# A change to a kernel

A Trainium2 kernel in raw Bass. Each change is traced through the code before it is run; then its result is given, and at the end why.

## The inputs

From the reference program:

~~~python
kernel_name = 'mk_gnn_preln_d4_gnn_r8_1c03f0'
~~~

The reference program's inputs, by name, type and shape:

~~~text
x: float32 [12500, 64]
src: int32 [200000]
dst: int32 [200000]
edge_attr_32: float32 [200000, 32]
edge_type_16: int32 [200000]
L0_gnn_weight: float32 [16, 64, 64]
L0_gnn_h_bias: float32 [64]
L0_gnn_loop_weight: float32 [64, 64]
L1_gnn_W: float32 [64, 128]
L1_gnn_b: float32 [64]
L2_gnn_W1: float32 [160, 128]
L2_gnn_b1: float32 [128]
L2_gnn_W2: float32 [128, 64]
L2_gnn_b2: float32 [64]
L2_gnn_Wn: float32 [64, 64]
L2_gnn_bn: float32 [64]
L3_gnn_u: float32 [256, 64]
L3_gnn_W1: float32 [96, 128]
L3_gnn_b1: float32 [128]
L3_gnn_W2: float32 [192, 64]
L3_gnn_b2: float32 [64]
~~~

## The kernel

This version passes the check below. Parts that the changes do not touch are left out, as marked.

~~~python
from contextlib import ExitStack
import concourse.bass as bass
from concourse import mybir
F32 = mybir.dt.float32
BF16 = mybir.dt.bfloat16
I32 = mybir.dt.int32
ALU = mybir.AluOpType
ACT = mybir.ActivationFunctionType
AX = mybir.AxisListType
DVE_ENGINE = mybir.EngineType.DVE
SP_ENGINE = mybir.EngineType.SP
ACT_ENGINE = mybir.EngineType.Activation
PE_ENGINE = mybir.EngineType.PE
P = 128
# ... lines 15 to 24 left out
NPAD = NB * BLK
# ... lines 26 to 29 left out
PER = 8
SLOTS = 4
# ... lines 32 to 120 left out
def span_of(group):
    return next(span for end, span in SPANS if group < end)
assert NB % 2 == 0 and GE == 512 and DENSE_1 % PER == 0 and BLK * 9 > DENSE_NODES
def gnn_program(nc, x, src, dst, edge_attr, edge_type, w_rel, b_rel, w_loop, w_sum, b_sum,
# ... lines 125 to 135 left out
    with ExitStack() as ctx:
        def sb(name, shape, dt=F32, scope=ctx):
            return scope.enter_context(nc.sbuf_tensor(name, shape, dt))
# ... lines 139 to 207 left out
def setup(nc, sem, env):
# ... lines 209 to 235 left out
    with ExitStack() as scope:
        def sb(name, shape, dt=F32):
            return scope.enter_context(nc.sbuf_tensor(name, shape, dt))
# ... lines 239 to 272 left out
        sum_ps = scope.enter_context(nc.psum_tensor("sum_ps", [P, 512], F32))
# ... lines 274 to 291 left out
        with nc.Block() as block:
# ... lines 293 to 394 left out
            def _(dve):
# ... lines 396 to 455 left out
                link(nc.vector.tensor_scalar(all_in[:, :], sum_ps[:, 0:1], float(E), None, ALU.is_equal))
                link(nc.vector.scalar_tensor_tensor(out=fast[:, :], in0=sum_ps[:, 1:2], scalar=0.0,
# ... lines 458 to 501 left out
                nc.vector.tensor_copy(schedule[:, 1:NB + 1], sum_ps[0:1, 64:64 + NB]).then_inc(schedule_made, 1)
# ... lines 503 to 505 left out
            def _(pe):
# ... lines 507 to 516 left out
                for n, (to, laid, c) in enumerate(lists):
                    if n >= 4:
                        pe.wait_ge(evacuated, n - 3)
                    if c == 0:
# ... lines 521 to 526 left out
                        if to is rel_dst:
                            pe.wait_ge(span_ready, 1)
                            nc.tensor.matmul(sum_ps[:, 0:2], ones[:, :], in_span[:, :], start=True,
# ... lines 530 to 546 left out
                nc.tensor.matmul(sum_ps[0:1, 64:64 + NB], ready[:, :], ident[0:NB, 0:NB], start=True,
# ... lines 548 to 580 left out
def first_nodes(nc, sem, xs, w0_parts, table, ident, env):
# ... lines 582 to 607 left out
    with ExitStack() as scope:
        def sb(n, shape, dt=F32):
            return scope.enter_context(nc.sbuf_tensor("first_" + n, shape, dt))
        def ps(n, shape):
            return scope.enter_context(nc.psum_tensor("first_" + n, shape, F32))
# ... lines 613 to 625 left out
        own_ps = ps("own_ps", [P, 512])
        ht_ps = ps("ht_ps", [P, 1024])
        row_ps = [ps(f"row_ps{i}", [P, 1024]) for i in range(2)]
# ... lines 629 to 823 left out
def layer_phase(nc, sem, layer, env):
# ... lines 825 to 846 left out
    FIRST = DENSE_1 // PER if dense else EARLY // PER if build else 0
# ... lines 848 to 887 left out
    if layer in (0, 2):
        attr_in = [sem(name + f"attr_in{g}") for g in range(PER)]
    if layer == 0:
        attr_ready = sem(name + "attr_ready")
    if mlp:
        rcv_in = [sem(name + f"rcv_in{g}") for g in range(PER)]
        flipped = sem(name + "flipped")
        flip_ready = sem(name + "flip_ready")
        pre_ready = sem(name + "pre_ready")
        pre_added = sem(name + "pre_added")
        relu_ready = sem(name + "relu_ready")
    if build:
        ones_ready = sem(name + "ones_ready")
        unpack_step = sem(name + "unpack_step")
        unpacked = sem(name + "unpacked")
        keys_turned = sem(name + "keys_turned")
        keys_out = sem(name + "keys_out")
        hot_ready = sem(name + "hot_ready")
        counted = sem(name + "counted")
        checked = sem(name + "checked")
        evacuated = sem(name + "evacuated")
        counts_stored = [sem(name + f"counts_stored{j}") for j in range(2)]
        certified = sem(name + "certified")
        cert_summed = sem(name + "cert_summed")
        control_step = sem(name + "control_step")
        early_w_in = sem(name + "early_w_in")
        early_attr_in = [sem(name + f"early_attr_in{j}") for j in range(2)]
        early_placed = sem(name + "early_placed")
        early_step = sem(name + "early_step")
        early_var = sem(name + "early_var")
        early_std = sem(name + "early_std")
        early_ready = sem(name + "early_ready")
        early_summed = sem(name + "early_summed")
        early_added = sem(name + "early_added")
        early_out = sem(name + "early_out")
        early_final = sem(name + "early_final")
    if dense:
        pair_in = [sem(name + f"pair_in{s}") for s in range(PIECES)]
        piece_in = [sem(name + f"piece_in{j}") for j in range(3)]
        piece_done = sem(name + "piece_done")
        low_copied = sem(name + "low_copied")
        combined = sem(name + "combined")
        frame_added = sem(name + "frame_added")
        low_added = sem(name + "low_added")
    SLOT_PER, SLOT, DONE = 1, 1 + PER - SLOTS, 1 + PER
    block_final = sem(name + "block_final")
    staged = sem(name + "staged")
    if build:
        fold_turned = sem(name + "fold_turned")
        fold_copied = sem(name + "fold_copied")
        folded = sem(name + "folded")
        fold_ready = sem(name + "fold_ready")
    post_ready = sem(name + "post_ready")
    x_posted = sem(name + "x_posted")
    step = sem(name + "step")
    var_ready = sem(name + "var_ready")
    std_ready = sem(name + "std_ready")
    h_ready = sem(name + "h_ready")
    pair_high = sem(name + "pair_high")
    pair_low = sem(name + "pair_low")
    turn_begun = sem(name + "turn_begun")
    turned = sem(name + "turned")
    ht_ready = sem(name + "ht_ready")
    own_ready = sem(name + "own_ready")
    rows_ready = sem(name + "rows_ready")
    rows_copied = sem(name + "rows_copied")
    stored = sem(name + "stored")
    tail_stored = sem(name + "tail_stored")
    zero_ready = sem(name + "zero_ready")
    ht_zeroed = sem(name + "ht_zeroed")
    with ExitStack() as scope:
        def sb(n, shape, dt=F32):
            return scope.enter_context(nc.sbuf_tensor(name + n, shape, dt))
        def ps(n, shape=(P, 512), dt=F32):
            return scope.enter_context(nc.psum_tensor(name + n, list(shape), dt))
        if mlp:
            acc = sb("hidden_acc", [P, ACC_W])
        idx_slot = [sb(f"idx{g}", [P, TILES], I32) for g in range(PER)]
        msg = [sb(f"msg{g}", [P, TILES, 2 * D], F16) if dense else
               sb(f"msg{g}", [P, TILES, width if layer else DEG + 1]) for g in range(PER)]
        sel = [sb(f"sel{j}", [P, TILES, P], F16 if dense else F32) for j in range(SLOTS)]
        attr = [sb(f"attr{j}", [P, TILES * FE]) for j in range(SLOTS)] if layer in (0, 2) else None
        if mlp:
            sum_ps = [ps(f"sum_ps{i}") for i in range(2)]
            window_iota = ps("window_iota")[:, 0:P]
            sel_bf = [sb(f"sel_bf{j}", [P, TILES, P], BF16) for j in range(SLOTS)]
            sel_t = [sb(f"sel_t{i}", [P, TILES * P]) for i in range(2)]
            attr_t = [sb(f"attr_t{i}", [P, P]) for i in range(2)]
            rcv = [sb(f"rcv{j}", [P, H]) for j in range(SLOTS)]
            flip_ps = ps("flip_ps")
            sel_ps = flip_ps[:, 0:TILES * P // 2].bitcast(BF16)
            attr_ps = flip_ps[:, TILES * P // 2:TILES * P // 2 + P]
            pre_ps = [ps(f"pre_ps{i}") for i in range(2)]
        else:
            sum_ps = [ps(f"sum_ps{i}") for i in range(2)]
            window_iota = ps("window_iota")[:, 0:P]
        stage_rows = {0: D, 1: DEG + 1, 2: H, 3: DEG + 1}[layer]
        stage = sb("stage", [P, BLK])
        mean = sb("mean", [P, KW])
        rstd = sb("rstd", [P, KW])
        if not final:
            xc = sb("xc", [P, KW, D])
            sq = sb("sq", [P, KW, D])
            h = sb("h", [P, KW, D])
            own_rows = DEG + 1 if nxt == 2 else D + 1
            ht = sb("ht", [own_rows, BLK])
        pair = sb("pair", [P, KW, 2, D], F16) if paired else None
        rows = sb("rows", [P, KW, D + 2 * H]) if nxt == 2 else None
        zero_rows = sb("zero_rows", [P, H]) if nxt == 2 else None
        post_ps = ps("post_ps")
        own_ps = post_ps
        ht_ps = ps("ht_ps") if mlp else post_ps
        row_ps = [ps(f"row_ps{i}")[:, 0:D + 2 * H] for i in range(2)] if nxt == 2 else None
        out_w = D + 1 if nxt == 2 else D
        stores = 1 if final else 2
        steps = {0: 9, 1: 12, 2: 10, 3: 1}[layer]
        halves = [range(0, 4), range(4, KW)]
        out_blocks = out[0:(NB - 1) * BLK, :].rearrange("(b k p) f -> b p k f", p=P, k=KW)
        if build:
            HOT, STAGES = 3, 2
            low_hot = [sb(f"low_hot{j}", [P, TILES, P], BF16) for j in range(HOT)]
            hot_words = TILES * HOT_W // 2
            hot_room = sb("hot_room", [P, HOT * hot_words])
            frame_hot = [hot_room[:, j * hot_words:(j + 1) * hot_words].bitcast(BF16).rearrange(
                "p (u c) -> p u c", u=TILES) for j in range(HOT)]
            strip_bytes = 2 * HALF_ROWS * STRIP_COLS
            strip = [env["early_room"][:, j * strip_bytes // 4:(j + 1) * strip_bytes // 4].bitcast(F8)
                     for j in range(STAGES)]
            cert = sb("cert", [P, STRIP_COLS])
            direct = sb("direct", [P, 2 * CHECKED])
            found = sb("found", [P, 2])
            cover = sb("cover", [P, -(-LIST_CH // TILES)])
            ones = sb("ones", [P, P])
            last_f = sb("last_f", [P, 1])
            unit_ps = [ps(f"unit_ps{i}", (P, 1024)) for i in range(2)]
            cert_ps, cover_ps = unit_ps[0][:, 0:1], unit_ps[0][:, 1:2]
            def room_of(m, t, dt):
                return strip[m % 2][:, t * 2048:(t + 1) * 2048].bitcast(dt).rearrange("p (c e) -> p c e", c=TILES)
            CHUNKS = [range(c, min(c + TILES, LIST_CH)) for c in range(0, LIST_CH, TILES)]
            CHUNK_EVERY, BEGIN, END = 2, EARLY + 14, NG - 4
            CHUNK_FROM = EARLY + 3
            early_x, rel_key, early_row = env["early_x"], env["rel_key"], env["early_row"]
            ends = [0, RELS * EARLY_NODES, RELS * (EARLY_NODES + D)]
            for words in 2 * [TILES * (DEG + 1)] + 2 * [TILES * P] + 2 * [TILES * FE]:
                ends.append(ends[-1] + words)
            assert ends[-1] <= HOT * hot_words
            in_hot = [hot_room[:, a:b] for a, b in zip(ends, ends[1:])]
            by_rel = in_hot[0][0:DEG + 1, :].rearrange("p (n r) -> p n r", r=RELS)
            early_w = in_hot[1][0:D, :]
            early_msg = [at.rearrange("p (u f) -> p u f", u=TILES) for at in in_hot[2:4]]
            early_sel = [at.rearrange("p (u n) -> p u n", u=TILES) for at in in_hot[4:6]]
            early_attr = in_hot[6:8]
            early_mean = sb("early_mean", [P, TILES])
            early_rstd = sb("early_rstd", [P, TILES])
            early_xc = sb("early_xc", [P, TILES, D])
            early_sq = sb("early_sq", [P, TILES, D])
            early_rest = sb("early_rest", [P, EARLY_NODES])
            early_ps = [unit_ps[j][0:DEG + 1, 0:P] for j in range(2)]
            early_out_ps = unit_ps[0][0:D, 512:512 + EARLY_NODES]
            EARLY_STEPS = 7
            assert EARLY % PER == 0 and P // RELS == SPANS[0][1] and EARLY <= SPANS[0][0]
            assert EARLY + 4 < min(first_step.values())
            chunk_at = {CHUNK_FROM + CHUNK_EVERY * m: m for m in range(len(CHUNKS))}
            assert max(chunk_at) < BEGIN
            weight = [sum(tiles * (3 * width + 11) for width, tiles, _, _ in held) +
                      6 * sum(width for width, _, _, _ in held) + 12 for _, held in UNITS]
            units_before, u, spent = [0], 0, 0
            for q in range(NG):
# ... lines 1056 to 1068 left out
        if dense:
# ... lines 1070 to 1074 left out
            panel_ps = [ps(f"panel_ps{j}") for j in range(2)]
# ... lines 1076 to 1117 left out
        with nc.Block() as block:
# ... lines 1119 to 1148 left out
            def _(sp):
# ... lines 1150 to 1248 left out
                if mlp:
                    for q in range(NG):
                        if q % PER == 0:
                            bases = load_ordered(SP_ENGINE, q)
                        load_attr_group(q)
                        load_rcv_group(q, bases[q % PER])
                    bases = load_bases(SP_ENGINE, 0, first * PER, SLOTS)
                    for g in range(SLOTS):
                        load_attr(NIT, first, g, bases[g])
                    sp.sem_inc(branch_begun, 1)
                last = load_last(sp)
                with sp.Fori(0, load_passes(sp)) as p:
                    with sp.Fori(0, last) as j:
# ... lines 1262 to 1264 left out
                        bases = load_bases(SP_ENGINE, p, i * PER + SLOTS, highest=NPAD) if mlp else [None] * PER
                        following = sp.snap((i + 1) % ITERS)
                        for g in range(PER):
# ... lines 1268 to 1271 left out
                            if g + SLOTS < PER:
                                load_attr(n, i, g + SLOTS, bases[g])
                            else:
                                load_attr(n + 1, following, g + SLOTS - PER, bases[g])
# ... lines 1276 to 1487 left out
            def _(dve):
                nc.vector.tensor_scalar(window_iota, iota[:, :], masked[:, 0:1], None, ALU.add).then_inc(shifted, 1)
# ... lines 1490 to 1516 left out
                def select(n, i, g, span=P):
# ... lines 1518 to 1521 left out
                    nc.vector.tensor_tensor(to[:, :, 0:span], rel.unsqueeze(2).to_broadcast([P, TILES, span]),
                                            window_iota[:, 0:span].unsqueeze(1).to_broadcast([P, TILES, span]),
# ... lines 1524 to 1529 left out
                def select_group(q):
                    select(q // PER, FIRST + q // PER, q % PER, P if mlp else span_of(FIRST * PER + q))
                def add_sums(n, g, base, span=P):
                    dve.wait_ge(summed, n * PER + g + DONE)
                    dve.wait_ge(acc_added, n * PER + g + 2)
                    to = acc[0:sums, bass.ds(base, span)]
                    if dense:
                        nc.vector.tensor_tensor(to, to, sum_ps[g % 2][D:2 * D, 0:span], ALU.add).then_inc(low_added, 1)
                        dve.wait_ge(low_added, n * PER + g + 1)
                    nc.vector.tensor_tensor(to, to, sum_ps[g % 2][0:sums, 0:span], ALU.add).then_inc(acc_added, 1)
                def edges(n, p, i):
                    if mlp:
                        for t in range(PER):
                            add_sender(n, t)
                            select(n + (t + 3) // PER, i + (t + 3) // PER, (t + 3) % PER)
                            if t == 0:
                                bases = load_bases(DVE_ENGINE, p, i * PER)
                            else:
                                add_sums(n, t - 1, bases[t - 1])
                        add_sums(n, PER - 1, bases[PER - 1])
                    else:
                        select(n, i, 0)
                        bases = load_bases(DVE_ENGINE, p, i * PER)
                        for t in range(PER):
                            if t + 1 < PER:
                                select(n, i, t + 1)
                            add_sums(n, t, bases[t])
                    dve.wait_ge(acc_added, (n + 1) * PER + 2)
                def make_early(e):
# ... lines 1559 to 1569 left out
                    nc.vector.tensor_tensor(
                        early_sel[e % 2][:, :, :],
                        rel_key[:, e * TILES:(e + 1) * TILES].unsqueeze(2).to_broadcast([P, TILES, P]),
                        window_iota.unsqueeze(1).to_broadcast([P, TILES, P]), ALU.is_equal).then_inc(early_ready, 1)
# ... lines 1574 to 1635 left out
                def make_hots(k):
# ... lines 1637 to 1641 left out
                    nc.vector.tensor_tensor(
                        low_hot[k % HOT][:, :, :],
                        low_key[:, k * TILES:(k + 1) * TILES].unsqueeze(2).to_broadcast([P, TILES, P]),
                        window_iota.unsqueeze(1).to_broadcast([P, TILES, P]), ALU.is_equal)
# ... lines 1646 to 1720 left out
                        dve.wait_ge(post_ready, m + 1)
                        add = post_ps[:, 0:KW * out_w].rearrange("p (k f) -> p k f", f=out_w)
                        share_b = share[:, bass.ds(b, 1), :].rearrange("p a k -> p (a k)").unsqueeze(2)
                        if nxt == 2:
                            link(nc.vector.tensor_scalar(share_b, add[:, :, D:D + 1], 1.0, None, ALU.max))
                            dve.sem_inc(branch_begun, 1)
                            link(nc.vector.reciprocal(share_b, share_b))
                        if mlp:
                            link(nc.vector.tensor_tensor(sq[:, :, :], add, share_b.to_broadcast([P, KW, D]),
                                                         ALU.mult))
                            add = sq[:, :, :]
                        add_to_x(add[:, :, 0:D])
                        dve.sem_inc(x_posted, 1)
                    if final:
                        return
                    if part == 2:
                        norm_steps(nc, link, xb, mean[:, :], rstd[:, :], xc, sq)
                        dve.sem_inc(var_ready, 1)
                    if part == 4:
                        dve.wait_ge(std_ready, m + 1)
                        link(nc.vector.reciprocal(rstd[:, :], rstd[:, :]))
                        if nxt != 2:
                            dve.wait_ge(stored, 16 * stores * (m + 1))
                        nc.vector.scalar_tensor_tensor(
                            out=h[:, :, :], in0=xc[:, :, :], scalar=0.0,
                            in1=rstd[:, :].unsqueeze(2).to_broadcast([P, KW, D]), op0=ALU.max,
                            op1=ALU.mult).then_inc(h_ready, 1)
                    if part == 6 and paired:
                        dve.wait_ge(pair_high, m + 1)
                        nc.vector.scalar_tensor_tensor(out=pair[:, :, 1, :], in0=h[:, :, :], scalar=HIGH,
                                                       in1=pair[:, :, 0, :], op0=ALU.mult,
                                                       op1=ALU.subtract).then_inc(pair_low, 1)
                    if part == 10 and nxt == 2:
                        dve.wait_ge(rows_copied, (m + 1) * KW + 2)
                        add_to_x(rows[:, :, 0:D])
                        dve.sem_inc(branch_begun, 1)
                    elif part == 10:
                        dve.wait_ge(own_ready, m + 1)
                        add_to_x(own_ps[:, 0:KW * D].rearrange("p (k f) -> p k f", k=KW))
                        dve.sem_inc(branch_begun, 1)
                def node_parts(parts, b, m):
                    for part in parts:
                        node_part(part, b, m)
                def nodes(b, m):
                    dve.wait_ge(stored, 16 * stores * (static_blocks + 1))
                    node_parts(range(PARTS), b, m)
                steps_done = [0]
                def control_link(ins):
                    steps_done[0] += 1
                    ins.then_inc(control_step, 1)
                    dve.wait_ge(control_step, steps_done[0])
                def find_bad_counts():
                    control_link(nc.vector.tensor_reduce(found[:, 0:1], cert[:, :], AX.X, ALU.max))
                    control_link(nc.vector.tensor_reduce(found[:, 1:2], direct[:, :], AX.X, ALU.max))
                    control_link(nc.vector.tensor_tensor(found[:, 0:1], found[:, 0:1], found[:, 1:2], ALU.max))
                    control_link(nc.vector.tensor_scalar(found[:, 0:1], found[:, 0:1], COUNT_MAX, None, ALU.is_ge))
                    control_link(nc.vector.tensor_reduce(found[:, 1:2], cover[:, :], AX.X, ALU.add))
                def control_later():
                    dve.wait_ge(cert_summed, 1)
                    later, later_masked = env["ordered"][1], env["masked"][1]
                    control_link(nc.vector.tensor_scalar(later[:, :], cert_ps, 0.0, ordered[:, 0:1],
                                                         ALU.is_equal, ALU.mult))
                    control_link(nc.vector.scalar_tensor_tensor(out=later[:, :], in0=cover_ps,
                                                                scalar=float(DENSE_EDGES), in1=later[:, :],
                                                                op0=ALU.is_equal, op1=ALU.mult))
                    control_link(nc.vector.tensor_scalar(keep[:, :], later[:, :], -1.0, None, ALU.mult))
                    make_control(nc, control_link, env["control"][1], later, later_masked, last_f,
                                 env["passes_f"], env["schedule"])
                def next_window(p):
                    nc.vector.tensor_scalar(window_iota, window_iota, float(P), None,
                                            ALU.add).then_inc(shifted, 1)
                    dve.wait_ge(shifted, p + 3)
                if mlp:
                    for q in range(3):
                        select_group(q)
                    for q in range(LAST_STEP):
                        if q % PER == 0 and q < NG:
                            next_bases = load_ordered(DVE_ENGINE, q)
                        if q < NG:
                            add_sender(q // PER, q % PER)
                        if q + 3 < NG:
                            select_group(q + 3)
                        if 0 < q <= NG:
                            add_sums((q - 1) // PER, (q - 1) % PER, bases[(q - 1) % PER])
                        if q % PER == 0 and q < NG:
                            bases = next_bases
                        if q in parts_at:
                            if parts_at[q][0][0] == 0:
                                dve.wait_ge(acc_added, min(q, NG) + 2)
                            node_parts(*parts_at[q])
                if build:
                    unpacks, checks, certs = [0], [0], [0]
                    select_group(0)
                    for q in range(NG):
                        if q % PER == 0:
                            bases = load_ordered(DVE_ENGINE, FIRST * PER + q)
                        if q + 1 < NG:
                            select_group(q + 1)
                        if q < EARLY:
                            if q % PER == 0:
                                next_early = load_early_bases(q)
                            make_early(q)
                        if 0 < q <= EARLY:
                            add_early(q - 1, early_bases[(q - 1) % PER])
                        if q < EARLY and q % PER == 0:
                            early_bases = next_early
                        if q == EARLY + 2:
                            finish_early(q)
                        if q in chunk_at:
                            unpack(chunk_at[q])
                        hots_to(quads_before[q], quads_before[q + 1])
                        check_to(units_before[q + 1])
                        if q in parts_at:
                            if parts_at[q][0][0] == 0:
                                dve.wait_ge(acc_added, q + 2)
                            node_parts(*parts_at[q])
                        add_sums(q // PER, q % PER, bases[q % PER], span_of(FIRST * PER + q))
                    certify_to(len(STRIPS))
                    dve.wait_ge(certified, len(STRIPS))
                    find_bad_counts()
                    dve.wait_ge(acc_added, NG + 2)
                    for q in range(NG, LAST_STEP):
                        if q in parts_at:
                            node_parts(*parts_at[q])
                    control_later()
                if dense:
                    for q in range(groups_by[0]):
                        select_group(q)
                    panels_done = groups_done = 0
                    for z in range(LAST_STEP):
                        k = z // (PIECES * CUTS) - 1
                        if z % (PIECES * CUTS) == 0 and 0 <= k < len(PANELS):
                            dve.wait_ge(acc_added, groups_done + 2)
                            combine(k)
                            panels_done = k + 1
                        if z + 1 < STEPS:
                            for q in range(groups_by[z], groups_by[z + 1]):
                                select_group(q)
                        if 0 < z <= STEPS:
                            for q in range(groups_by[z - 2] if z > 1 else 0, groups_by[z - 1]):
                                if q % PER == 0:
                                    bases = load_ordered(DVE_ENGINE, FIRST * PER + q)
                                dve.wait_ge(frame_added, 2 * panels_done)
                                add_sums(q // PER, q % PER, bases[q % PER], span_of(FIRST * PER + q))
                                groups_done = q + 1
                        if z in parts_at:
                            if parts_at[z][0][0] == 0:
                                dve.wait_ge(frame_added, 2 * panels_done)
                                dve.wait_ge(acc_added, groups_done + 2)
                            node_parts(*parts_at[z])
                    dve.wait_ge(frame_added, 2 * len(PANELS))
                dve.wait_ge(acc_added, NG + 2)
                nc.vector.tensor_copy(window_iota, iota[:, :]).then_inc(shifted, 1)
                dve.wait_ge(shifted, 2)
                if mlp:
                    first = nc.s_assert_within(load_first(dve), min_val=0, max_val=ITERS - 1,
                                               skip_runtime_bounds_check_because="the table holds iterations")
                    for g in range(3):
                        select(NIT, first, g)
                run(dve, DVE_ENGINE, edges, nodes, next_window)
            @block.tensor
            def _(pe):
                pe.sem_inc(summed, PER)
                if build:
                    pe.wait_ge(ones_ready, 3)
                    nc.tensor.transpose(post_ps[:, 0:DEG + 1], wp3a[:, :], ident[0:DEG + 1, 0:DEG + 1]
                                        ).then_inc(fold_turned, 1)
# ... lines 1888 to 1914 left out
                def sum_up(n, g, span=P):
                    j = g % SLOTS
                    pe.wait_ge(acc_added, n * PER + g + 1)
                    if mlp:
                        pe.wait_ge(relu_ready, n * PER + g + 1)
                    else:
                        pe.wait_ge(sel_ready, n * PER + g + 1)
                        pe.wait_ge(gathered[g], (n + 1) * TILES * 16)
                    if layer == 0:
                        pe.wait_ge(attr_ready, n * PER + g + 1 + SLOTS)
                    rows = 2 * D if dense else sums
                    for u in range(TILES):
                        last = nc.tensor.matmul(sum_ps[g % 2][0:rows, 0:span], msg[g][:, u, 0:rows], sel[j][:, u, 0:span],
                                                start=u == 0, stop=u == TILES - 1)
                    last.then_inc(summed, 1)
                def edges(n, p, i):
                    for t in range(PER):
# ... lines 1932 to 1934 left out
                        sum_up(n, t)
# ... lines 1936 to 1971 left out
                        at = col - held[0][2]
                        for t in range(tile, tile + tiles):
                            k = t // TILES
                            if t % TILES == 0 or t == held[0][3]:
                                pe.wait_ge(hot_ready, k + 1)
                            hot = frame_hot[k % HOT][:, t % TILES, HOT_END - HI * width:HOT_END - HI * width +
                                                     2 * HALF_ROWS * width]
                            for half in range(2):
                                last = nc.tensor.matmul(
                                    to[:, half, :, at:at + width], low_hot[k % HOT][:, t % TILES, :],
                                    hot[:, half * HALF_ROWS * width:(half + 1) * HALF_ROWS * width].rearrange(
                                        "p (h c) -> p h c", c=width),
                                    start=t == tile, stop=t == tile + tiles - 1)
                            last.then_inc(counted, 1)
                def multiply_piece(k, s, part):
                    cols, held, _, _ = PANELS[SEQUENCE[k]]
                    if s == 0 and part == 0 and k >= 2:
                        pe.wait_ge(combined, k - 1)
                    at, h0 = k * PIECES + s, s * PIECE
                    rows = min(PIECE, HI - h0)
                    if part == 0:
                        if k == 0:
                            pe.wait_ge(pair_in[s], 16)
                        pe.wait_ge(piece_in[at % RING], 16 * (at // RING) + 16)
                    of = piece[at % RING][:, 0:held * rows * cols].rearrange("p (s h c) -> p s h c", s=held, h=rows)
                    for w in range(h0 + rows * part // CUTS, h0 + rows * (part + 1) // CUTS):
                        last = nc.tensor.matmul(
                            panel_ps[k % 2][:, 0:held * cols].rearrange("p (s c) -> p s c", s=held),
                            pairs[:, w // KW, (w % KW) * 2 * D:(w % KW + 1) * 2 * D],
                            of[:, :, w - h0, :], start=w == 0, stop=w == HI - 1)
                    last.then_inc(piece_done, 1)
                def node_part(part, b, m):
                    if part == 1:
                        weights, k_rows = sum_weights, D + 1 if layer == 0 else stage_rows
                        pe.wait_ge(staged, m + 1)
                        for k in range(KW):
                            to = post_ps[:, k * out_w:(k + 1) * out_w]
                            last = nc.tensor.matmul(to, stage[0:k_rows, k * P:(k + 1) * P],
                                                    weights[0:k_rows, 0:out_w], start=True, stop=True)
                        last.then_inc(post_ready, 1)
                    if final:
                        return
                    if part in (5, 7):
                        t = (part - 5) // 2
                        pe.wait_ge(h_ready, m + 1)
                        pe.wait_ge(ht_ready, m * 2 + t + 1)
                        pe.sem_inc(turn_begun, 1)
                        for k in halves[t]:
                            at = (k - halves[t][0]) * P
                            last = nc.tensor.transpose(ht_ps[0:D, at:at + P], h[:, k, :], ident[:, :])
                        last.then_inc(turned, 1)
                    if part == 9:
                        pe.wait_ge(ht_ready, m * 2 + 3)
                    if part == 9 and nxt != 2:
                        for k in range(KW):
                            last = nc.tensor.matmul(own_ps[:, k * D:(k + 1) * D], ht[:, k * P:(k + 1) * P],
                                                    own_weights[:, 0:D], start=True, stop=True)
                        last.then_inc(own_ready, 1)
                    if part == 9 and nxt == 2:
                        for k in range(KW):
                            pe.wait_ge(rows_copied, m * KW + k + (2 if k == 0 else 1))
                            nc.tensor.matmul(row_ps[k % 2],
                                             ht[:, k * P:(k + 1) * P], own_weights[:, :],
                                             start=True, stop=True).then_inc(rows_ready, 1)
                def node_parts(parts, b, m):
                    for part in parts:
                        node_part(part, b, m)
                def nodes(b, m):
                    node_parts(range(PARTS), b, m)
                if mlp:
                    def flip_group(q):
                        flip(q // PER, q % PER)
                    def hidden_group(q):
                        hidden(q // PER, q % PER)
                    flip_group(0)
                    flip_group(1)
                    hidden_group(0)
                    for q in range(LAST_STEP):
                        if q + 2 < NG:
                            flip_group(q + 2)
                        if q + 1 < NG:
                            hidden_group(q + 1)
                        if q < NG:
                            sum_up(q // PER, q % PER)
                        if q in parts_at:
                            node_parts(*parts_at[q])
                    flip(NIT, 0)
                    flip(NIT, 1)
                    hidden(NIT, 0)
                if build:
                    for q in range(LAST_STEP):
                        if q < NG:
                            sum_up(q // PER, q % PER, span_of(FIRST * PER + q))
                            if q < EARLY:
                                sum_early(q)
                            if q == EARLY + 1:
                                weigh_early()
                            if q in chunk_at:
                                turn_keys(chunk_at[q])
                            for u in range(units_before[q], units_before[q + 1]):
                                count_unit(u)
                        if q in parts_at:
                            node_parts(*parts_at[q])
                if dense:
                    for z in range(LAST_STEP):
                        if z in parts_at:
                            node_parts(*parts_at[z])
                        if z < STEPS:
                            multiply_piece(z // (PIECES * CUTS), z // CUTS % PIECES, z % CUTS)
                            for q in range(groups_by[z - 1] if z else 0, groups_by[z]):
                                sum_up(q // PER, q % PER, span_of(FIRST * PER + q))
                if build:
                    pe.wait_ge(control_step, 5)
                    pe.wait_ge(evacuated, len(UNITS))
                    nc.tensor.matmul(unit_ps[0][:, 0:2], ones[:, :], found[:, :], start=True, stop=True
                                     ).then_inc(cert_summed, 1)
                run(pe, PE_ENGINE, edges, nodes)
_INS = ["x", "src", "dst", "edge_attr_32", "edge_type_16", "L0_gnn_weight", "L0_gnn_h_bias",
        "L0_gnn_loop_weight", "L1_gnn_W", "L1_gnn_b", "L2_gnn_W1", "L2_gnn_b1", "L2_gnn_W2", "L2_gnn_b2",
        "L2_gnn_Wn", "L2_gnn_bn", "L3_gnn_W1", "L3_gnn_b1", "L3_gnn_W2", "L3_gnn_b2"]
def kernel(**inputs):
    import numpy as _np
    import concourse.bacc as _bacc
    from concourse import mybir as _mybir
    from concourse.bass_utils import run_bass_kernel_spmd as _run
    nc = _bacc.Bacc("TRN2", target_bir_lowering=False, num_devices=1)
    arrays, args = {}, []
    for name in _INS:
        a = _np.ascontiguousarray(inputs[name])
        arrays[f"in_{name}_dram"] = a
        args.append(nc.dram_tensor(f"in_{name}_dram", a.shape, _mybir.dt.from_np(a.dtype),
                                   kind="ExternalInput").ap())
    out = nc.dram_tensor("out_0_dram", (N, D), _mybir.dt.float32, kind="ExternalOutput").ap()
    gnn_program(nc, *args, out)
    r = _run(nc, [arrays], core_ids=[0])
    return r.results[0]["out_0_dram"]
~~~

## The check

Each version is built for the chip and then run in the instruction-level simulator with its race detector on. The run must end, and the outputs must be finite and agree with the reference within bounds. A version can fail by a data race, a semaphore race, a deadlock, NaN or inf, wrong values, a read of memory that it has not written, or a refusal by the build. The simulator fills memory that was never written with NaN and refuses most reads of bytes that still belong to an earlier tile.

## Change 1, to the kernel above

~~~diff
--- before.py
+++ after.py
@@ -968,8 +968,9 @@
         sel = [sb(f"sel{j}", [P, TILES, P], F16 if dense else F32) for j in range(SLOTS)]
         attr = [sb(f"attr{j}", [P, TILES * FE]) for j in range(SLOTS)] if layer in (0, 2) else None
         if mlp:
-            sum_ps = [ps(f"sum_ps{i}") for i in range(2)]
-            window_iota = ps("window_iota")[:, 0:P]
+            sum_bank = ps("sum_bank")
+            sum_ps = [sum_bank[:, i * P:(i + 1) * P] for i in range(2)]
+            window_iota = sum_bank[:, 2 * P:3 * P]
             sel_bf = [sb(f"sel_bf{j}", [P, TILES, P], BF16) for j in range(SLOTS)]
             sel_t = [sb(f"sel_t{i}", [P, TILES * P]) for i in range(2)]
             attr_t = [sb(f"attr_t{i}", [P, P]) for i in range(2)]
~~~

### Trace

1. The diff has one hunk, in the `if mlp:` branch of `layer_phase`. Three PSUM tensors, `sum_ps0`, `sum_ps1` and `window_iota` (each `[P, 512]` F32, one bank), become one tensor `sum_bank`. `sum_ps[0]` is columns 0-127, `sum_ps[1]` columns 128-255, `window_iota` columns 256-383. No semaphore, shape of a use, or loop changes.

2. Legality and space. 3 * 128 = 384 columns of 512 fit. Uses are `sum_ps[g % 2][0:rows, 0:span]` with span at most P = 128, and `window_iota[:, 0:span]`, so no index exceeds its slice. `sum_ps[i]` is now an access pattern; slicing it again is what `window_iota` already received in `window_iota[:, 0:span].unsqueeze(1)`. PSUM use shrinks by two banks. Nothing to refuse here.

3. Who touches the bank. TensorE writes it in `sum_up`: `nc.tensor.matmul(sum_ps[g % 2][0:rows, 0:span], msg[g]..., sel[j]..., start=u == 0, ...)`. VectorE reads it in `add_sums` (`to, to, sum_ps[g % 2][0:sums, 0:span]`), reads `window_iota` in `select`, and writes it in `next_window` and in the first `tensor_scalar`. The Trainium skill's PSUM page says two engines on one bank and quadrant at the same time collide, at disjoint columns too. So the question is whether a `sum_up` matmul can run while VectorE reads `window_iota` or the other half.

4. Accumulation bits first. `start=True` for group g clears the whole bank's bits on the written quadrants. Groups are issued in order on TensorE, each with u = 0..TILES-1 consecutively, so no group is open when another starts. Data of the other half stays. `window_iota` data is VectorE-written and no matmul addresses it. This is not a source of wrong values.

5. Group against group. Does the matmul of group q+1 wait for `add_sums(q)`? `sum_up(n, g)` waits `acc_added >= n*PER + g + 1`. `add_sums(n, g)` waits `acc_added >= n*PER + g + 2` and then increments by 1, so before group 0 the count is 2 and after group q it is q + 3. `sum_up` of group q waits q + 1: for q = 0, 1; q = 1, 2 (the initial value); q = 2, 3, reached after `add_sums(0)`. So the matmuls for q = 1 need only the initial 2, and can run while VectorE is in `add_sums(0)`, reading columns 0-127. In general `sum_up(q)` requires `add_sums(q-2)` and not `add_sums(q-1)`. This is the two-buffer scheme, which presumed two banks.

6. Does another wait close it? `sum_up` in mlp also waits `relu_ready >= q + 1`. The relu is made from hidden group q, whose chain uses `add_sender` (VectorE, visible by call). In the unrolled loop, VectorE at step q issues `add_sender(q)`, `select_group(q+3)`, `add_sums(q-1)`. Group q's relu follows `add_sender(q)`, which precedes `add_sums(q-1)` in VectorE's order. So `relu_ready` for q can be reached before `add_sums(q-1)` starts, and nothing makes it later. The bodies of `add_sender` and `hidden` are left out, but an order of `add_sums(q-1)` before `add_sender(q)` is contrary to the printed issue order. With q = 1: VectorE does `add_sender(1)`, `select(4)`, `add_sums(0)`; TensorE after `sum_up(0)` does `flip_group(3)`, `hidden_group(2)`, then `sum_up(1)`.

7. Could `hidden_group(q+1)`, issued before `sum_up(q)` on TensorE, supply the order? At TensorE step 1 it issues `flip_group(3)`, `hidden_group(2)`, then `sum_up(1)`. `flip(3)` may need `select(3)`, issued on VectorE at step 0, before `add_sums(0)`. `hidden(2)` uses `pre_ps[0]`, two-deep; its reuse plausibly waits for `add_sender(0)`, again before `add_sums(0)`. None of the printed lines brings `add_sums(0)` into the chain.

8. `window_iota` against matmuls. `select_group(q+3)` reads `window_iota` at step q, between `add_sender(q)` and `add_sums(q-1)`. `sum_up(q)` waits for relu after `add_sender(q)`, and for `add_sums(q-2)`; both are issued before that `select`. So the matmul of group q may overlap the read of columns 256-383 in the same bank. `sel_ready` is not waited in the mlp arm, and its requirement there would be group q, selected three steps earlier. A large `select`, [P, TILES, 128], is a long read, so overlap is likely on the simulated schedule.

9. Same pattern in the run-time `edges`: `add_sender(n, t)`, `select`, `add_sums(t-1)`, so it repeats. Layers outside mlp keep separate banks. The waits still match increments, so no deadlock and no semaphore race arises; values would be right if the collision did no harm.

10. Forecast: TensorE writes and VectorE reads of `sum_bank` on the same bank and quadrants have no ordering, both for `select` against `sum_up` and for `add_sums(q-1)` against `sum_up(q)`. The race detector should report a PSUM bank conflict first. The residual doubt is whether it counts disjoint columns in one bank.

Verdict before the run: it fails with a data race (chance of passing: 12 in 100).

### Result

The version failed with a data race.

~~~text
PsumBankConflict: PSUM bank conflict (core 0): PE WRITE(layer2_sum_bank) and the earlier DVE READ(layer2_sum_bank) both use PSUM bank 0, partitions 0-31, and nothing orders them: the earlier instruction is DVE instruction #4840 and engine PE is only synchronized with DVE instructions through #4839.
Prior Instruction I-51683 : DVE TensorTensor wait:S[layer2_summed]>=8 out=[dt.bfloat16@layer2_sel_bf3_set:[[512, 128], [1, 512]]] in=[dt.float32@rel_dst_set+12:[[1600, 128], [1, 4], [0, 128]], dt.float32@layer2_sum_bank_set+256:[[512, 128], [0, 4], [1, 128]]] op=AluOpType.is_equal  update:S[layer2_sel_ready]++1
Current Instruction I-58069 :  PE Matmult wait:S[layer2_relu_ready]>=1 out=[dt.float32@layer2_sum_bank_set:[[512, 128], [1, 128]]] in=[dt.float32@layer2_sel0_set:[[512, 128], [1, 128]], dt.float32@layer2_msg0_set:[[512, 128], [1, 128]]] start_tensor_calc=True stop_tensor_calc=False tile_size=(128, 128) tile_position=(0, 0) 
~~~

## Trying a fix

Step 8 found it: DVE #4840 is `select_group(3)` reading `window_iota`; PE's `sum_up` of group 0, through `relu_ready>=1`, knows DVE only through #4839, likely `add_sender(0)`. Repair: issue `select` before `add_sender`; for step 5's overlap, wait for the previous group's `add_sums`.

~~~diff
--- before.py
+++ after.py
@@ -1542,6 +1542,6 @@
                     if mlp:
                         for t in range(PER):
+                            select(n + (t + 3) // PER, i + (t + 3) // PER, (t + 3) % PER)
                             add_sender(n, t)
-                            select(n + (t + 3) // PER, i + (t + 3) // PER, (t + 3) % PER)
                             if t == 0:
                                 bases = load_bases(DVE_ENGINE, p, i * PER)
@@ -1798,8 +1798,8 @@
                         if q % PER == 0 and q < NG:
                             next_bases = load_ordered(DVE_ENGINE, q)
+                        if q + 3 < NG:
+                            select_group(q + 3)
                         if q < NG:
                             add_sender(q // PER, q % PER)
-                        if q + 3 < NG:
-                            select_group(q + 3)
                         if 0 < q <= NG:
                             add_sums((q - 1) // PER, (q - 1) % PER, bases[(q - 1) % PER])
@@ -1916,5 +1916,5 @@
                 def sum_up(n, g, span=P):
                     j = g % SLOTS
-                    pe.wait_ge(acc_added, n * PER + g + 1)
+                    pe.wait_ge(acc_added, n * PER + g + (2 if mlp else 1))
                     if mlp:
                         pe.wait_ge(relu_ready, n * PER + g + 1)
~~~

`sum_up(q)` now follows `select(q+3)` through the relu and `add_sums(q-1)` through `acc_added`. The next read, `select(q+4)`, likely waits `summed >= q+9`, which `sum_up(q)` supplies; the message's 8 for group 3 fits `SLOT`. No printed wait closes a cycle, since `sum_up(q-1)` needs only `add_sender(q-1)`. The risk is a left-out wait in `select`, `flip` or `hidden` that relied on the old order, or another unordered access to the bank. Chance of passing: 83 in 100.

The patched version passed the check.

The run confirms that the patch as a whole orders `sum_bank`; it was not run on a chip. It cures the fault and keeps the single bank. It gives up the overlap of `sum_up(q)` with `add_sums(q-1)` and with `select(q+3)`. No run tested a hunk alone. The patched `sum_up(q-1)` does not need only `add_sender(q-1)`: its raised count also needs `add_sums(q-2)`. VectorE issues that too before `select(q+3)`, so it closes no cycle. The `summed` wait in `select`, the content of #4839 and the chain from `add_sender` to the relu were guesses at left-out lines.

## Why change 1 failed

The Trainium skill's PSUM page says that two engines in one bank and quadrant at the same time collide, whatever the columns, and the checker reports two engines' accesses to one bank and quadrant when nothing orders them, whatever the columns. Before the change each `sum_ps` and `window_iota` had a bank of its own, so waits that ordered only the reuse of one `sum_ps` half were enough.

A chip would be harmed where the two overlap in time: the page measures error 1004 and wrong data for such readers.

The trace in hindsight. Step 8 decided it, and it holds: the matmul of group q waits only for VectorE work issued before the select of group q+3.

Step 3 missed one VectorE write of `window_iota`, the `tensor_copy` before `run`. It comes after the wait for `acc_added` at `NG + 2`, so the matmuls of all the unrolled groups are ordered before it.

Steps 5 to 7 describe a second pair, `add_sums(q-1)` against `sum_up(q)`. The message does not report it. The patched version orders it by the raised `acc_added` count, and no run shows whether the check would have reported it next.

Steps 6 and 7 rested on the left-out bodies of `add_sender`, `flip` and `hidden`; for the reported pair the message settles that they add no order. It also settles step 10's doubt: disjoint columns of one bank conflict.

To carry over. When PSUM tensors are merged into one bank, check that every two accesses from different engines among TensorE, VectorE and ScalarE to one bank and 32-partition quadrant are ordered, reads included and whatever the columns. That includes data such as `window_iota` that no matmul addresses. Waits written for two-buffer overlap order the reuse of the same buffer and can leave the other engine's latest access to the other buffer unordered.
